# A change to a kernel

A Trainium2 kernel in raw Bass. Each change is traced through the code before it is run; then its result is given, and at the end why.

## The inputs

From the reference program:

~~~python
kernel_name = 'mk_gnn_ffn_d2_gnn_r8_2711c7'
~~~

The reference program's inputs, by name, type and shape:

~~~text
x: float32 [12500, 256]
src: int32 [212500]
dst: int32 [212500]
L0_gnn_W: float32 [256, 256]
L0_gnn_att_src: float32 [4, 64]
L0_gnn_att_dst: float32 [4, 64]
L0_gnn_bias: float32 [256]
L0_ffn_Wr: float32 [256, 8]
L0_ffn_br: float32 [8]
L0_ffn_W1: float32 [8, 256, 256]
L0_ffn_b1: float32 [8, 256]
L0_ffn_g1: float32 [8, 256]
L0_ffn_be1: float32 [8, 256]
L0_ffn_m1: float32 [8, 256]
L0_ffn_v1: float32 [8, 256]
L0_ffn_W2: float32 [8, 256, 256]
L0_ffn_b2: float32 [8, 256]
L0_ffn_g2: float32 [8, 256]
L0_ffn_be2: float32 [8, 256]
L0_ffn_m2: float32 [8, 256]
L0_ffn_v2: float32 [8, 256]
L0_ffn_Wo: float32 [8, 256, 256]
L0_ffn_bo: float32 [8, 256]
L1_gnn_W: float32 [256, 256]
L1_gnn_att_src: float32 [8, 32]
L1_gnn_att_dst: float32 [8, 32]
L1_gnn_bias: float32 [256]
L1_gnn_gamma: float32 [256]
L1_gnn_beta: float32 [256]
L1_ffn_W_gat: float32 [256, 16]
L1_ffn_att_src: float32 [4, 4]
L1_ffn_att_dst: float32 [4, 4]
L1_ffn_b_gat: float32 [16]
L1_ffn_ln_gamma: float32 [16]
L1_ffn_ln_beta: float32 [16]
L1_ffn_W1: float32 [4, 256, 512]
L1_ffn_b1: float32 [4, 512]
L1_ffn_W2: float32 [4, 512, 256]
L1_ffn_b2: float32 [4, 256]
L1_ffn_edge_index: int32 [2, 131072]
~~~

## The kernel

This version passes the check below. Parts that the changes do not touch are left out, as marked.

~~~python
from contextlib import ExitStack
import concourse.bass as bass
from concourse import mybir
ALU = mybir.AluOpType
ACT = mybir.ActivationFunctionType
AX = mybir.AxisListType
F32 = mybir.dt.float32
I32 = mybir.dt.int32
P = 128
NODES, DIM = 12500, 256
NB = -(-NODES // P)
CHUNK = 4
# ... lines 13 to 28 left out
LOT = 4
SPAN = 32
class Ctx:
# ... lines 32 to 44 left out
    def ps(self, name, shape, dt=F32):
        return self.stack.enter_context(self.nc.psum_tensor(f"{self.stage}_{name}", list(shape), dt))
# ... lines 47 to 83 left out
def sort_keys(nc, K, name, src, dst, keys, tag, own, tables):
# ... lines 85 to 91 left out
    assert M == 1 << LB and edges + owned <= M and M % 512 == 0 and PB == 7
# ... lines 93 to 97 left out
    with Ctx(nc, name) as c:
# ... lines 99 to 101 left out
        across = [c.ps(f"across{q}", [P, 4, P]) for q in range(Q)]
        tables.place(c)
        assert tables.SLOTS == PB and tables.LOT == 8
# ... lines 105 to 114 left out
        with nc.Block() as block:
# ... lines 116 to 129 left out
            def _(dve):
# ... lines 131 to 205 left out
                assert now == settled(M) and n == ahead(PB + 1)
# ... lines 207 to 225 left out
class FirstTables:
    SLOTS, LOT, STORES = 7, 8, 4
    def __init__(self, nc, K, name, xin, ws, table, ready):
        self.nc, self.K, self.name, self.ws, self.ready = nc, K, name, ws, ready
        self.xv, self.tv = (t.rearrange("(b p) d -> p b d", p=P) for t in (xin, table))
        self.N = table.shape[0] // P // 2
        self.pairs = [range(s * self.LOT, min(s * self.LOT + self.LOT, self.N)) for s in range(self.SLOTS)]
        assert self.pairs[-1].stop == self.N and len(self.pairs[-1]) > 0
        self.done = [p.stop for p in self.pairs]
    def place(self, c):
        L, C = self.LOT, self.ws.shape[2]
# ... lines 237 to 243 left out
        self.xTp = [c.ps(f"xTp{h}", [P, KC, 2, P]) for h in range(2)]
        self.hp = [c.ps(f"hp{j}", [P, 512]) for j in range(2)]
# ... lines 246 to 265 left out
    def count(self, dve, slot, half):
        nc, mv = self.nc, self.mv[slot % 2]
        pairs = self.pairs[slot][half * self.LOT // 2:(half + 1) * self.LOT // 2]
        for n in pairs:
            dve.wait_ge(self.x_in[n % len(self.x)], 16 * (n // len(self.x) + 1))
            for j in range(2):
                m = nc.vector.bn_stats(self.stats[:, (n % self.LOT) * 2 + j, :], self.x[n % len(self.x)][:, j, :])
        if pairs:
            m.then_inc(self.counted, 1)
            dve.wait_ge(self.counted, sum(len(self.pairs[s]) > h * self.LOT // 2
                                          for s in range(slot + 1) for h in range(2) if (s, h) <= (slot, half)))
            for n in pairs:
                for j in range(2):
                    m = nc.vector.bn_aggr(mv[:, (n % self.LOT) * 2 + j, :], self.stats[:, (n % self.LOT) * 2 + j, :])
            m.then_inc(self.var_ready, len(pairs))
    def scale(self, dve, slot):
        nc, h, w = self.nc, slot % 2, 2 * len(self.pairs[slot])
        if slot >= 2:
            dve.wait_ge(self.xn_ready, self.done[slot - 2])
        dve.wait_ge(self.sd_ready, slot + 1)
        nc.vector.reciprocal(self.rstd[h][:, 0:w, :], self.sd[h][:, 0:w, :]).then_inc(self.inverted, 1)
        dve.wait_ge(self.inverted, slot + 1)
# ... lines 288 to 290 left out
    def even(self, act):
        nc, ST = self.nc, self.STORES
        def root(slot):
            w, h = 2 * len(self.pairs[slot]), slot % 2
            act.wait_ge(self.var_ready, self.done[slot])
            nc.scalar.activation(self.sd[h][:, 0:w, :], self.mv[h][:, 0:w, 1:2], ACT.Sqrt, bias=self.K["eps"][:, 0:1])\
                .then_inc(self.sd_ready, 1)
        def norm(slot):
            h = slot % 2
            act.wait_ge(self.scaled, slot + 1)
            if slot:
                act.wait_ge(self.xT_ready, self.done[slot - 1])
            for n in self.pairs[slot]:
                for j in range(2):
                    q = (n % self.LOT) * 2 + j
                    m = nc.scalar.activation(self.xn[n % self.LOT][:, j, :], self.x[n % len(self.x)][:, j, :],
# ... lines 307 to 322 left out
        for slot, pairs in enumerate(self.pairs):
            if slot + 1 < self.SLOTS:
                root(slot + 1)
# ... lines 326 to 331 left out
            if slot + 1 < self.SLOTS:
                norm(slot + 1)
    def multiply(self, pe, slot):
        nc, pairs = self.nc, self.pairs[slot]
        def turn(n):
# ... lines 337 to 339 left out
            for k in range(KC):
                for j in range(2):
                    mm = nc.tensor.transpose(self.xTp[n % 2][:, k, j, :], self.xn[n % self.LOT][:, j, k * P:(k + 1) * P],
# ... lines 343 to 359 left out
class RouterOrder:
    SLOTS, LOCAL, SEP, PIECES = 6, 4, 32, 7
    def __init__(self, nc, K, c, name, src, dst, sorted_keys, seps, firsts, start, count):
# ... lines 363 to 368 left out
        assert E == P * M and M == 1 << self.LB and M == 2 * CHUNK * P and self.PB == 7
        SEP = self.SEP
        assert M == SEP * SEP and NB % self.PIECES == 0 and NB % 2 == 0
# ... lines 372 to 425 left out
    def turn(self, pe, banks, count):
        pe.wait_ge(self.turn_ready, count)
        for q, bank in enumerate(banks):
            for h in range(4):
                mm = self.nc.tensor.transpose(bank[:, h, :], self.keys[0][:, (4 * q + h) * P:(4 * q + h + 1) * P],
                                              self.K["ident"][:, :])
            mm.then_inc(self.turned, 1)
    def vector(self, dve, banks):
# ... lines 434 to 483 left out
        assert now == 0
# ... lines 485 to 489 left out
        assert spent == self.SLOTS * self.LOCAL
        for j in range(1, self.PB + 1):
            now = j % 2
            for q, bank in enumerate(banks):
                dve.wait_ge(turned, turns + q + 1)
                (keep, turn), (o_keep, o_turn) = flips(j, bank[:, :, :]), flips(j, columns(keys[now], q))
# ... lines 496 to 499 left out
            for slot in range(1, 5):
                for k in range(j - max(2 * slot - 3, 0) - 1, max(j - 2 * slot, -1), -1):
                    exchange(*apart(keys[now], 1 << k), *apart(keys[1 - now], 1 << k))
                if slot == 4:
                    assert now == 0
# ... lines 505 to 507 left out
            for q, bank in enumerate(banks):
                dve.wait_ge(turned, turns + q + 1)
                nc.vector.tensor_copy(columns(keys[now], q), bank[:, :, :]).then_inc(moved, 1)
# ... lines 511 to 518 left out
            assert now == 0
# ... lines 520 to 534 left out
        assert self.PIECES < 2 * self.SLOTS
# ... lines 536 to 575 left out
class EdgeSums:
    G, LAG = 42, 1
    def __init__(self, nc, K, c, cols, H, F, table, sorted_keys, start, count, nodes, made, fill, rsum, endi, has):
        self.nc, self.K, self.cols, self.H, self.table = nc, K, cols, H, table
        self.nodes, self.made = nodes, made
        self.fill, self.rsum, self.sorted_keys, self.start, self.count = fill, rsum, sorted_keys, start, count
        self.W, self.D, self.X = H + F, F // H, 2 * H + F
# ... lines 583 to 585 left out
        assert self.REST > 0 and self.NG % 2 == 0
# ... lines 587 to 607 left out
        assert cols - -(-2 * (cols + 1) // X) >= 2 * self.G
# ... lines 609 to 617 left out
    def split_keys(self, dve):
        nc, cols, has, first, tmpn = self.nc, self.cols, self.has, self.first, self.tmpn
        dst, dstf, inner, before = self.dst, self.dstf, self.lone, self.run
# ... lines 621 to 647 left out
        assert link.n == self.SPLIT
    def span(self, g):
        return (g * self.G, self.G if g < self.NG else self.REST)
    LOTS, AHEAD = 8, 4
    def fetch(self, pool, outputs):
        nc, G = self.nc, self.G
# ... lines 654 to 657 left out
        for g in range(self.NG + 1):
# ... lines 659 to 661 left out
            lots = [col + n * j // self.LOTS for j in range(self.LOTS)]
            for u in range(col, col + n):
                if u in lots:
                    now = g * self.LOTS + lots.index(u) - self.AHEAD
# ... lines 666 to 683 left out
    def highs(self, dve, g, col, n, landed):
        nc, H, W, X = self.nc, self.H, self.W, self.X
# ... lines 686 to 711 left out
        assert link.n == self.HIGHS
    def sums(self, dve, g, col, n):
        nc, H, W, D = self.nc, self.H, self.W, self.D
# ... lines 715 to 728 left out
        assert link.n == self.SUMS
    def finish(self):
        nc, K, H, W, D, X, NG = self.nc, self.K, self.H, self.W, self.D, self.X, self.NG
        col, n = self.span(NG)
        with Ctx(nc, "rf") as c:
            turned = c.ps("turned", [P, 3, P])
            backp = c.ps("backp", [P, 2, W])
# ... lines 736 to 745 left out
            with nc.Block() as block:
# ... lines 747 to 757 left out
                def _(pe):
# ... lines 759 to 763 left out
                    for q, t in enumerate((total, high)):
                        mm = nc.tensor.transpose(backp[:, q, :], t[0:W, 0:P], K["ident"][0:W, 0:W])
# ... lines 766 to 778 left out
                def _(dve):
# ... lines 780 to 807 left out
                    link(copy(wide[:, 1, :], backp[:, 1, :]))
# ... lines 809 to 814 left out
                    link(tt(join[:, 1, :], join[:, 1, :], backp[:, 0, :], ALU.mult))
# ... lines 816 to 818 left out
def edge_layout(nc, K, name, keys, cols, lay, lasts, arena):
    KB = cols // P
    assert keys.shape[1] == cols and KB % 4 == 0
    with Ctx(nc, name) as c:
# ... lines 823 to 831 left out
        before = c.sb("before", [P, 1])
# ... lines 833 to 836 left out
        turnp = [c.ps(f"turnp{j}", [P, 4, P]) for j in range(4)]
        besidep, tallyp, countp = (c.ps(n, [P, 2, P]) for n in ("besidep", "tallyp", "countp"))
# ... lines 839 to 847 left out
        here, there, after = nodef[:, 1:cols + 1], nodef[:, 0:cols], nodef[:, 2:cols + 2]
        with nc.Block() as block:
# ... lines 850 to 870 left out
            def _(pool):
                nc.gpsimd.iota(minus[:, :], [[0, 1]], base=-1, channel_multiplier=1).then_inc(numbered, 1)
                nc.gpsimd.iota(quadi[:, :], [[0, 1]], base=0, channel_multiplier=LOT).then_inc(numbered, 1)
# ... lines 874 to 900 left out
                pe.wait_ge(head_ready, 1)
                for k in range(KB):
                    mm = nc.tensor.matmul(tallyp[:, 0, 0:NB], tiled(srcf)[:, k, :], tiled(pads)[:, k, 0:NB],
                                          start=(k == 0), stop=(k == KB - 1))
                mm.then_inc(tallied, 1)
                pe.wait_ge(tally_ready, 1)
                nc.tensor.matmul(countp[:, 0, 0:NB], upto[:, :], tally[:, :], start=True, stop=True)
                nc.tensor.matmul(countp[:, 1, 0:NB], K["ones"][:, :], tally[:, :], start=True, stop=True)\
                    .then_inc(counted, 1)
            @block.vector
            def _(dve):
                link = Link(dve, ch)
                tt, ts, stt = nc.vector.tensor_tensor, nc.vector.tensor_scalar, nc.vector.scalar_tensor_tensor
                copy = nc.vector.tensor_copy
                ints = keys[:, :].bitcast(I32)
                def take(g):
                    f, k = groups[g]
                    dve.wait_ge(turned, g + 1)
                    copy(views[f][:, k:k + 4, :], turnp[g % 4][:, :, :]).then_inc(taken, 1)
                link(ts(work, ints, NODE_MASK, None, ALU.bitwise_and))
                dve.sem_inc(src_ready, 1)
                link(nc.vector.memset(beside[:, :], 0.0))
                link(copy(beside[:, 1:P + 1], K["ident"][:, :]))
                link(nc.vector.memset(none[:, :], -1.0))
                link(ts(node[:, :], ints, NODE_BITS + 1, NODE_MASK, ALU.arith_shift_right, ALU.bitwise_and))
                link(copy(here, node[:, :]))
                dve.sem_inc(shifted, 1)
                link(ts(last[:, :], tiled(here)[:, :, P - 1], float(NB * P - 1), None, ALU.min))
                dve.sem_inc(reach_ready, 1)
                dve.wait_ge(src_done, 1)
                link(ts(work, node[:, :], P - 1, None, ALU.bitwise_and))
                dve.sem_inc(low_ready, 1)
                link(ts(pads, here, float(NB * P), -4.0 * P, ALU.is_ge, ALU.mult))
                dve.wait_ge(low_done, 1)
                link(stt(out=low, in0=low, scalar=-1.0, in1=pads, op0=ALU.mult, op1=ALU.add))
                dve.sem_inc(mark_ready, 1)
                dve.wait_ge(beside_in, 1)
                link(copy(nodef[:, 0:1], besidep[:, 0, 0:1]))
                link(copy(nodef[:, cols + 1:cols + 2], besidep[:, 0, 1:2]))
                link(nc.vector.memset(nodef[0:1, 0:1], -1.0))
                link(tt(ends[:, :, 0, :], tiled(here), tiled(there), ALU.not_equal))
                link(tt(ends[:, :, 1, :], tiled(here), tiled(after), ALU.not_equal))
                link(nc.vector.tensor_reduce(cont[:, :, :], ends[:, :, :, :], AX.X, ALU.max))
                link(ts(cont[:, :, :], cont[:, :, :], LOW, None, ALU.mult))
                dve.sem_inc(cont_ready, 1)
                for g in range(len(groups) // 2):
                    take(g)
                link(ts(headi[:, 0, :], tiled(node[:, :])[:, :, 0], P - 1, None, ALU.bitwise_and))
                link(ts(headi[:, 1, :], tiled(node[:, :])[:, :, 0], 7, None, ALU.arith_shift_right))
                link(copy(headf[:, :, :], headi[:, :, :]))
                dve.wait_ge(turned, len(groups) // 2)
                for q, t in enumerate((srcf, pads)):
                    link(tt(tiled(t), K["iota"][:, :].unsqueeze(1).to_broadcast([P, KB, P]),
                            headf[:, q, :].unsqueeze(2).to_broadcast([P, KB, P]), ALU.is_equal))
                dve.sem_inc(head_ready, 1)
                dve.wait_ge(numbered, 2)
                link(copy(before[:, :], minus[:, :]))
                link(ts(upto[:, :], K["iota"][:, :], before[:, 0:1], None, ALU.is_gt))
                for g in range(len(groups) // 2, len(groups)):
                    take(g)
                dve.wait_ge(tallied, 1)
                link(copy(tally[:, :], tallyp[:, 0, 0:NB]))
                dve.sem_inc(tally_ready, 1)
                dve.wait_ge(reach_in, 16)
                link(ts(away, reach[:, 0:cols], -1.0, before[:, 0:1], ALU.mult, ALU.add))
                link(ts(away, away, P - 1, None, ALU.bitwise_and))
                link(tt(step, reach[:, 1:cols + 1], reach[:, 0:cols], ALU.subtract))
                link(tt(side[:, :, 1], away, step, ALU.is_ge))
                dve.sem_inc(mark_ready, 1)
                dve.wait_ge(counted, 1)
                link(nc.vector.tensor_tensor_scan(tile[:, :], K["ones"][:, 0:NB], countp[:, 1, 0:NB], -1.0, ALU.mult,
                                                  ALU.add))
                link(tt(tile[:, :], tile[:, :], countp[:, 1, 0:NB], ALU.subtract))
                link(tt(tile[:, :], tile[:, :], countp[:, 0, 0:NB], ALU.add))
                link(copy(tilei[:, :], tile[:, :]))
                link(ts(rank[:, :], tilei[:, :], LOT - 1, None, ALU.bitwise_and))
                link(ts(tilei[:, :], tilei[:, :], 2, 9, ALU.arith_shift_right, ALU.logical_shift_left))
                link(tt(rank[:, :], rank[:, :], tilei[:, :], ALU.bitwise_or))
                assert LOT == 4 and P == 128
                link(tt(lasts, rank[:, :], quadi[:, 0:1].to_broadcast([P, NB]), ALU.bitwise_or))
# ... lines 981 to 992 stand in the diff
        carried = c.sb("carried", [P, W])
        src = [c.sb(f"src{a}", [P, T], I32) for a in range(2)]
        side = [c.sb(f"side{a}", [P, T, 2]) for a in range(2)]
        mark, keep = ([side[a][:, :, q] for a in range(2)] for q in range(2))
        ends = [c.sb(f"ends{a}", [P, 2, P]) for a in range(2)]
        fm, lm = ([ends[a][:, q, :] for a in range(2)] for q in range(2))
        both_cont = [c.sb(f"cont{a}", [P, T, 2]) for a in range(2)]
        cont = [both_cont[a][:, :, :].rearrange("p t q -> p q t") for a in range(2)]
        to = [c.sb(f"to{q}", [P, LOT, P]) for q in range(RING)]
        inn, innt = c.sb("inn", [P, P]), c.sb("innt", [P, T])
        fill, fwd, ad, bwd = (c.sb(n, [P, G, P]) for n in ("fill", "fwd", "ad", "bwd"))
        score, low = c.sb("score", [P, 2, G, P]), c.sb("low", [P, G, P])
        tails, cin = c.sb("tails", [P, 2, G, T]), c.sb("cin", [P, 2, G, T])
        over = c.sb("over", [P, 2, G, T + 1])
        heads, cinb = c.sb("heads", [P, G, T]), c.sb("cinb", [P, G, T])
        passb = c.sb("passb", [P, G, T + 1])
        fixc = c.sb("fixc", [P, G])
# ... lines 1010 to 1016 stand in the diff
             "a_turned", "d_turned", "f_turned", "weighed", "exp_ready", "fix_exp", "fix_ready", "fixed", "corrected",
             "msg_ready", "cleared", "scanned", "picked", "absolute", "to_ready", "summed", "added", "passed"))
        held = [c.sem(f"held{s}") for s in range(HELD)]
        METAS = 1 + P // T + 1
        with nc.Block() as block:
            @block.sync
            def _(sp):
                def load_src(a, k):
                    sp.dma_start(src[a][:, :], lay["srcs"][:, bass.ds(k * T, T)]).then_inc(src_in[a], 16)
                def load_meta(a, k):
                    sp.dma_start(side[a][:, :, :], lay["side"][:, bass.ds(k * T, T), :]).then_inc(meta_in[a], 16)
                    for q in range(P // T):
                        sp.dma_start(ends[a][q * T:(q + 1) * T, :, :].rearrange("t q e -> t (q e)"),
                                     lay["ends"][bass.ds(k * (2 * T * P), 2 * T * P)].rearrange("(t e) -> t e", e=2 * P))\
                          .then_inc(meta_in[a], 16)
                    sp.dma_start(both_cont[a][:, :, :].rearrange("p t q -> p (t q)"),
                                 lay["cont"][bass.ds(k * (2 * T), 2 * T)].partition_broadcast(P))\
                      .then_inc(meta_in[a], 16)
                def again(a, k, turn):
                    sp.wait_ge(landed[a], turn * (16 * T) + 16 * T)
                    load_src(a, k)
                    if k > 2:
                        keep_lots(k - 3, range(LOTS // 2, LOTS))
                        load_meta(1 - a, k - 1)
                    keep_lots(k - 2, range(LOTS // 2))
                def keep_lots(k, lots):
                    for q in lots:
                        sp.wait_ge(added, k * T + (q + 1) * LOT + BANKS)
                        s = q % HELD
                        sp.dma_start(sums[bass.ds((k * LOTS + q) * P, P), :],
                                     now[:, s * LOT:(s + 1) * LOT, :].rearrange("p u w -> p (u w)"))\
                          .then_inc(held[s], 16)
                for a in range(2):
                    load_src(a, a)
                    load_meta(a, a)
                if beside is not None:
                    beside(sp)
                again(0, 2, 0)
                for i in range(N // 2 - 1):
                    again(1, i * 2 + 3, i)
                    again(0, i * 2 + 4, i + 1)
                keep_lots(N - 3, range(LOTS // 2, LOTS))
                load_meta(0, N - 1)
                for k in (N - 2, N - 1):
                    keep_lots(k, range(LOTS))
                for s in range(HELD):
                    sp.wait_ge(held[s], N * LOTS // HELD * 16)
            @block.gpsimd
            def _(pool):
                def gather(a, u):
                    nc.gpsimd.indirect_dma_start(
                        slot[a][:, u, :], None, table,
                        bass.IndirectOffsetOnAxis(ap=src[a][:, u:u + 1], axis=0)).then_inc(landed[a], 16)
                def again(i, r):
                    pool.wait_ge(src_in[r], i * 16 + 32)
                    for q in range(LOTS):
                        pool.wait_ge(summed, i * (2 * T) + r * T + (q + 1) * LOT + RING * LOT)
                        pool.sem_inc(passed, 1)
                        for u in range(LOT):
                            gather(r, q * LOT + u)
                for a in range(2):
                    pool.wait_ge(src_in[a], 16)
                    pool.sem_inc(passed, 1)
                    for u in range(T):
                        gather(a, u)
                for i in range(N // 2 - 1):
                    for r in range(2):
                        again(i, r)
                again(N // 2 - 1, 0)
            @block.scalar
            def _(act):
                def rows_to(a, k, q, turn):
                    act.wait_ge(meta_in[a], turn * (16 * METAS) + 16 * METAS)
                    act.wait_ge(summed, k * T + (q + 1) * LOT)
                    s = q % RING
                    for u in range(LOT):
                        ab = nc.scalar.activation(to[s][:, u, :], K["iota"][:, :], ACT.Abs,
                                                  bias=mark[a][:, q * LOT + u:q * LOT + u + 1])
                    ab.then_inc(absolute, 1)
                    act.wait_ge(absolute, k * LOTS + q + 1)
                    nc.scalar.activation(to[s][:, :, :], to[s][:, :, :], ACT.Relu, bias=K["ones"][:, 0:1], scale=-1.0)\
# ... lines 1098 to 1106 stand in the diff
                    act.wait_ge(landed[a], turn * (16 * T) + 16 * T)
                    act.wait_ge(weighed, k * STEPS)
                    nc.scalar.copy(asrc[:, :, :], slot[a][:, :, AC].rearrange("p t h -> p h t")).then_inc(picked, 1)
                def early(a, k, turn):
                    rows_to(a, k, 0, turn)
                    weights(a, k)
                    for q in range(1, LOTS // 2 + 1):
                        rows_to(a, k, q, turn)
                def late(a, k, turn):
                    for q in range(LOTS // 2 + 1, LOTS):
                        rows_to(a, k, q, turn)
                act.sem_inc(summed, RING * LOT)
                pick(0, 0, 0)
                early(0, 0, 0)
                for i in range(N // 2 - 1):
                    pick(1, i * 2 + 1, i)
                    late(0, i * 2, i)
                    early(1, i * 2 + 1, i)
                    pick(0, i * 2 + 2, i + 1)
                    late(1, i * 2 + 1, i)
                    early(0, i * 2 + 2, i + 1)
                pick(1, N - 2, N // 2 - 1)
                late(0, N - 3, N // 2 - 1)
                early(1, N - 2, N // 2 - 1)
                late(1, N - 2, N // 2 - 1)
                pick(0, N - 1, N // 2)
                early(0, N - 1, N // 2)
                late(0, N - 1, N // 2)
            @block.tensor
            def _(pe):
                def turn_in(k):
                    pe.wait_ge(picked, k + 1)
                    for g in range(2 * G):
                        mm = nc.tensor.transpose(inp[:, g * P:(g + 1) * P],
                                                 asrc[:, 4 * g:4 * g + 4, :].rearrange("p h t -> p (h t)"),
                                                 K["ident"][:, :])
                    mm.then_inc(a_turned, 1)
                def turn_back(k):
                    pe.wait_ge(weighed, k * STEPS + 17)
                    for g in range(G):
                        mm = nc.tensor.transpose(backp[:, g * P:(g + 1) * P], low[:, g, :], K["ident"][:, :])
                    mm.then_inc(d_turned, 1)
                    pe.wait_ge(weighed, k * STEPS + 19)
                    for g in range(G):
                        mm = nc.tensor.transpose(firstp[0:1, g * P:(g + 1) * P], fixc[:, g:g + 1], K["ident"][:, :])
                    mm.then_inc(f_turned, 1)
                def correct(k):
                    pe.wait_ge(to_ready, k * LOTS + 1)
                    pe.wait_ge(fix_ready, k + 1)
                    nc.tensor.matmul(fixp[:, 0:H], to[0][0:1, 0, :], fix[0:1, :], start=True, stop=True)\
                      .then_inc(fixed, 1)
                def add_up(a, k, u):
# ... lines 1159 to 1165 stand in the diff
                        add_up(a, k, u)
                        if u == 1:
                            correct(k)
                def both(b, a, k):
                    turn_in(k)
                    for u in range(HEAD, T):
                        if u == HEAD + 15:
                            turn_back(k)
                        add_up(b, k - 1, u)
                    early(a, k)
                turn_in(0)
                turn_back(0)
                early(0, 0)
                for i in range(N // 2 - 1):
                    both(0, 1, i * 2 + 1)
                    both(1, 0, i * 2 + 2)
                both(0, 1, N - 2)
                for u in range(HEAD, T):
                    add_up(1, N - 2, u)
                turn_in(N - 1)
                turn_back(N - 1)
                early(0, N - 1)
                for u in range(HEAD, T):
                    add_up(0, N - 1, u)
            @block.vector
            def _(dve):
                tt, stt, ts = nc.vector.tensor_tensor, nc.vector.scalar_tensor_tensor, nc.vector.tensor_scalar
                scan, turn32 = nc.vector.tensor_tensor_scan, nc.vector.transpose
                back = lambda x: x[:, ::-1]
                wide = lambda x: x.rearrange("p q g e -> p (q g e)")
                def weigh(s, a, k, turn):
                    done = lambda n: dve.wait_ge(weighed, k * STEPS + n)
                    halved = lambda n: dve.wait_ge(scanned, k * 5 + n)
                    if s == 0:
                        dve.wait_ge(meta_in[a], turn * (16 * METAS) + 16 * METAS)
                        nc.vector.tensor_copy(over[:, :, :, 0:1], over[:, :, :, T:T + 1]).then_inc(weighed, 1)
                        ts(innt[:, :], cont[a][:, 0, :], 0.0, None, ALU.is_equal).then_inc(weighed, 1)
                        ts(inn[:, :], fm[a], 0.0, None, ALU.is_equal).then_inc(weighed, 1)
                        dve.wait_ge(a_turned, k + 1)
                        for g in range(G):
                            m = stt(out=fill[:, g, :], in0=fm[a], scalar=0.0, in1=inp[:, (G + g) * P:(G + g + 1) * P],
                                    op0=ALU.is_lt, op1=ALU.mult)
                        m.then_inc(weighed, 1)
                    elif s == 1:
                        for g in range(G):
                            m = scan(fwd[:, g, :], fm[a], inp[:, g * P:(g + 1) * P], LOW, ALU.add, ALU.max)
                        m.then_inc(weighed, 1)
                        done(4)
                        for g in range(G):
                            m = scan(ad[:, g, :], inn[:, :], fill[:, g, :], 0.0, ALU.mult, ALU.add)
                        m.then_inc(weighed, 1)
                    elif s == 2:
                        done(6)
                        for q, x in enumerate((fwd, ad)):
                            for g in range(G):
                                m = turn32(tails[:, q, g, :], x[:, g, P - T:P])
                        m.then_inc(weighed, 1)
                    elif s == 3:
                        done(7)
                        for g in range(G):
                            m = scan(over[:, 0, g, 1:T + 1], cont[a][:, 0, :], tails[:, 0, g, :], over[:, 0, g, 0:1],
                                     ALU.add, ALU.max)
                        for g in range(G):
                            m = scan(over[:, 1, g, 1:T + 1], innt[:, :], tails[:, 1, g, :], over[:, 1, g, 0:1],
                                     ALU.mult, ALU.add)
                        m.then_inc(weighed, 1)
                    elif s == 4:
                        done(8)
                        for q in range(2):
                            for g in range(G):
                                m = turn32(cin[:, q, g, :], over[:, q, g, 0:T])
                        m.then_inc(weighed, 1)
                    elif s == 5:
                        done(9)
                        for g in range(G):
                            m = scan(fwd[:, g, :], fm[a], fwd[:, g, :], cin[:, 0, g, T - 1:T], ALU.add, ALU.max)
                        m.then_inc(scanned, 1)
                        for g in range(G):
                            m = scan(ad[:, g, :], inn[:, :], fill[:, g, :], cin[:, 1, g, T - 1:T], ALU.mult, ALU.add)
                        m.then_inc(weighed, 1)
                    elif s == 6:
                        halved(1)
                        for g in range(G):
                            m = scan(back(bwd[:, g, :]), back(lm[a]), back(fwd[:, g, :]), LOW, ALU.add, ALU.max)
                        m.then_inc(scanned, 1)
                        done(10)
                        tt(score[:, 0, :, :], inp[:, 0:G * P].rearrange("p (g e) -> p g e", e=P), ad[:, :, :], ALU.add)\
                            .then_inc(weighed, 1)
                    elif s == 7:
                        halved(2)
                        for g in range(G):
                            m = turn32(heads[:, g, :], bwd[:, g, 0:T])
                        m.then_inc(scanned, 1)
                    elif s == 8:
                        halved(3)
                        for g in range(G):
                            m = scan(back(passb[:, g, 0:T]), back(cont[a][:, 1, :]), back(heads[:, g, :]), LOW, ALU.add,
                                     ALU.max)
                        m.then_inc(scanned, 1)
                    elif s == 9:
                        halved(4)
                        for g in range(G):
                            m = turn32(cinb[:, g, :], passb[:, g, 1:T + 1])
                        m.then_inc(scanned, 1)
                    elif s == 10:
                        halved(5)
                        for g in range(G):
                            m = scan(back(bwd[:, g, :]), back(lm[a]), back(fwd[:, g, :]), cinb[:, g, 0:1],
                                     ALU.add, ALU.max)
                        m.then_inc(weighed, 1)
                    elif s == 11:
                        done(12)
                        tt(score[:, 1, :, :], bwd[:, :, :], ad[:, :, :], ALU.add).then_inc(weighed, 1)
                        stt(out=fixc[:, :], in0=cin[:, 0, :, T - 1], scalar=fm[a][:, 0:1], in1=ad[:, :, 0],
                            op0=ALU.add, op1=ALU.add).then_inc(weighed, 1)
                    elif s == 12:
                        done(14)
                        stt(out=wide(score[:, :, :, :]), in0=wide(score[:, :, :, :]), scalar=SLOPE,
                            in1=wide(score[:, :, :, :]), op0=ALU.mult, op1=ALU.max).then_inc(weighed, 1)
                        stt(out=fixc[:, :], in0=fixc[:, :], scalar=SLOPE, in1=fixc[:, :], op0=ALU.mult, op1=ALU.max)\
                            .then_inc(weighed, 1)
                    elif s == 13:
                        done(16)
                        tt(low[:, :, :], score[:, 0, :, :], score[:, 1, :, :], ALU.subtract).then_inc(weighed, 1)
                        tt(fixc[:, :], fixc[:, :], score[:, 1, :, 0], ALU.subtract).then_inc(weighed, 1)
                    elif s == 14:
                        done(18)
                        ts(fixc[:, :], fixc[:, :], FLOOR, None, ALU.max).then_inc(weighed, 1)
                    elif s == 17:
                        dve.wait_ge(fix_exp, k + 1)
                        ts(fix[0:1, :], fix[0:1, :], -1.0, None, ALU.add).then_inc(fix_ready, 1)
                def message(a, k, u):
                    if u == 0:
                        dve.wait_ge(exp_ready, k + 1)
                    dve.wait_ge(added, k * T + u - LEAD + BANKS)
                    m = slot[a][:, u, 0:DIM].rearrange("p (h d) -> p h d", h=H)
                    tt(m, m, slot[a][:, u, WC].unsqueeze(2).to_broadcast([P, H, D]), ALU.mult).then_inc(msg_ready, 1)
                def add(a, k, u, alone=False):
                    before = now[:, (u - 1) % (HELD * LOT), :]
                    if u == 0 or alone:
                        dve.wait_ge(added, k * T + u + BANKS)
                    if u == 0:
                        dve.wait_ge(fixed, k + 1)
                        for cs, w in ((slice(0, DIM), D), (WC, 1)):
                            m = stt(out=carried[:, cs].rearrange("p (h d) -> p h d", h=H),
                                    in0=fixp[:, 0:H].unsqueeze(2).to_broadcast([P, H, w]), scalar=1.0,
                                    in1=before[:, cs].rearrange("p (h d) -> p h d", h=H), op0=ALU.add, op1=ALU.mult)
                        m.then_inc(corrected, 1)
                        dve.wait_ge(corrected, k + 1)
                        before = carried[:, :]
                    if u % LOT == 0:
                        s = u // LOT % HELD
                        if u // LOT < HELD:
                            if k > 0:
                                dve.wait_ge(held[s], k * (LOTS // HELD * 16))
                        else:
# ... lines 1322 to 1328 stand in the diff
                        if u == 1:
                            weigh(17, a, k, None)
                        if u >= LEAD:
                            add(a, k, u - LEAD)
                def both(o, a, k, turn):
                    for s in range(HEAD):
                        weigh(s, a, k, turn)
                        message(o, k - 1, HEAD + s)
                        add(o, k - 1, HEAD - LEAD + s)
                    for u in range(LEAD):
                        message(a, k, u)
                        if u == 1:
                            weigh(17, a, k, None)
                        add(o, k - 1, T - LEAD + u)
                    for u in range(LEAD, HEAD):
                        message(a, k, u)
                        add(a, k, u - LEAD)
                nc.vector.memset(now[:, HELD * LOT - 1, :], 0.0).then_inc(added, BANKS)
                nc.vector.memset(passb[:, :, T:T + 1], LOW).then_inc(cleared, 1)
                nc.vector.memset(over[:, 0, :, T:T + 1], LOW).then_inc(cleared, 1)
                nc.vector.memset(over[:, 1, :, T:T + 1], 0.0).then_inc(cleared, 1)
                dve.wait_ge(cleared, 3)
                for s in range(HEAD):
                    weigh(s, 0, 0, 0)
                early(0, 0)
                for i in range(N // 2 - 1):
                    both(0, 1, i * 2 + 1, i)
                    both(1, 0, i * 2 + 2, i + 1)
                both(0, 1, N - 2, N // 2 - 1)
                for u in range(HEAD, T):
                    message(1, N - 2, u)
                    add(1, N - 2, u - LEAD)
                for u in range(T - LEAD, T):
                    add(1, N - 2, u, True)
                for s in range(HEAD):
                    weigh(s, 0, N - 1, N // 2)
                early(0, N - 1)
                for u in range(HEAD, T):
                    message(0, N - 1, u)
                    add(0, N - 1, u - LEAD)
                for u in range(T - LEAD, T):
                    add(0, N - 1, u, True)
class Sums:
    def __init__(self, nc, c, sums, lasts, acc):
        self.nc, self.rows, self.lasts, self.acc = nc, sums.rearrange("r (u w) -> (r u) w", u=LOT), lasts, acc
        self.arrived = [c.sem(f"sums_arrived{s}") for s in range(2)]
        self.ready = c.sem("sums_ready")
        self.b, self.n, self.due = 0, 0, [0, 0]
    def fetch(self, pool, blocks):
        s = self.n % 2
        if self.n >= 2:
            pool.wait_ge(self.arrived[s], self.due[s])
        for b in range(self.b, self.b + blocks):
            self.nc.gpsimd.indirect_dma_start(self.acc[:, b, :], None, self.rows,
                                              bass.IndirectOffsetOnAxis(ap=self.lasts[:, b:b + 1], axis=0))\
                .then_inc(self.arrived[s], 16)
        self.b, self.n, self.due[s] = self.b + blocks, self.n + 1, self.due[s] + 16 * blocks
    def fetch_now(self, pool, blocks):
        self.fetch(pool, blocks)
        s = (self.n - 1) % 2
        pool.wait_ge(self.arrived[s], self.due[s])
        pool.sem_inc(self.ready, 1)
    def landed(self, eng, n, blocks):
        eng.wait_ge(self.arrived[n % 2], 16 * blocks * (n // 2 + 1))
def begin(nc, c, x, xp, arena, fill, layers):
    extra = ROWS - NODES
    copied = c.sem("x_copied")
    zero = arena[:, 0:extra * DIM // 100]
    take = extra * DIM // 100
    blank = fill.rearrange("(p c) w -> p (c w)", p=P)
    part = blank.shape[1] // 8
    assert part <= take
    with Ctx(nc, "begin") as s:
        loaded, cleared, ch = s.sem("loaded"), s.sem("cleared"), s.sem("ch")
        work = []
        for w, att_src, att_dst, ws, at in layers:
            F = w.shape[1]
            att, prod = arena[:, take:take + 2 * F], arena[:, take + 2 * F:take + (2 + KC) * F]
            work.append((w, att_src, att_dst, ws, at, F, att.rearrange("p (q f) -> p q f", q=2),
                         prod.rearrange("p (k f) -> p k f", k=KC)))
# ... lines 1409 to 1437 left out
def node_tables(nc, K, name, xin, ws, table, bias):
    N, XS, HS = NB // 2, 4, 4
    assert NB % 2 == 0
    C, TW = ws.shape[2], table.shape[1]
    with Ctx(nc, name) as c:
# ... lines 1443 to 1452 left out
        xTp = [c.ps(f"xTp{h}", [P, KC, 2, P]) for h in range(2)]
        hp = [[c.ps(f"hp{h}{j}", [P, 512]) for j in range(2)] for h in range(2)]
# ... lines 1455 to 1575 left out
def finish_and_route(nc, K, name, acc, H, xin, xout, gamma, ws, table, keep, arena, sums, start, count, fill):
    D = DIM // H
    N, R, AHEAD, LATE = NB // 2, 4, 10, 8
    C, TW = ws.shape[2], table.shape[1]
    assert NB % 2 == 0 and TW == C
    with Ctx(nc, name) as c:
# ... lines 1582 to 1597 left out
        xTp = [c.ps(f"xTp{h}", [P, KC, 2, P]) for h in range(2)]
        hp = [c.ps(f"hp{h}", [P, 2, C]) for h in range(2)]
# ... lines 1600 to 1794 left out
def mixing_weights(nc, c, name, arena, wr, br, w1, b1, bn1, w2, b2, bn2, wo, bo):
# ... lines 1796 to 1808 left out
    def issue(sp):
        with nc.allow_non_contiguous_dma("features of a parameter go to the partitions"):
# ... lines 1811 to 1816 left out
def mix_experts(nc, K, name, acc, H, bias, xin, xout, beta, lifted, w, order, spare, sums):
# ... lines 1818 to 1823 left out
    LINKS, XLINKS, AHEAD = 6, 6, 2
    with Ctx(nc, name) as c:
# ... lines 1826 to 1836 left out
        h1p = [c.ps(f"h1p{m}", [P, NT]) for m in range(KC)]
        h2p = [c.ps(f"h2p{m}", [P, NT]) for m in range(KC)]
        yp = [c.ps(f"yp{m}", [P, 2, DIM]) for m in range(2)]
        tp = [c.ps(f"tp{m}", [P, CHUNK, P]) for m in range(2)]
# ... lines 1841 to 1850 left out
        with nc.Block() as block:
# ... lines 1852 to 1868 left out
            def _(pool):
# ... lines 1870 to 1888 left out
                assert sums.b == NB
# ... lines 1890 to 1896 left out
                assert order.chunks + 6 == NCH - 1
# ... lines 1898 to 2012 left out
            def _(dve):
# ... lines 2014 to 2026 left out
                def normal(i, J=CHUNK):
# ... lines 2028 to 2041 left out
                    assert link.n == XLINKS
                def step(i, J, later, looped=False):
# ... lines 2044 to 2082 left out
                    assert link.n == LINKS
                assert NE == order.SLOTS + 2
# ... lines 2085 to 2095 left out
                assert next(ordering, True)
def expert_weights(nc, c, name, arena, w1, b1, w2, b2):
# ... lines 2098 to 2112 left out
    def issue(sp):
        with nc.allow_non_contiguous_dma("features of a bias go to the partitions"):
# ... lines 2115 to 2117 left out
def expert_outputs(nc, K, name, xin, z, w, edges, room):
# ... lines 2119 to 2127 left out
    with Ctx(nc, name) as c:
# ... lines 2129 to 2133 left out
        hp = [c.ps(f"hp{m}", [P, NT]) for m in range(HC)]
        yp = [c.ps(f"yp{m}", [P, 2, DIM]) for m in range(2)]
        tp = [c.ps(f"tp{m}", [P, CHUNK, P]) for m in range(2)]
# ... lines 2137 to 2142 left out
        with nc.Block() as block:
# ... lines 2144 to 2171 left out
            def _(pool):
                assert edges.LOTS == 2 * NE and (edges.NG + 1) * edges.LOTS - 1 - edges.AHEAD <= (NCH - 1) * 2 * NE + LAST // 2 * NE
# ... lines 2174 to 2248 left out
            def _(dve):
# ... lines 2250 to 2253 left out
                def normal(i, J=CHUNK):
# ... lines 2255 to 2259 left out
                    assert link.n == LINKS
# ... lines 2261 to 2278 left out
                assert NE == 4
# ... lines 2280 to 2288 left out
def choose_and_sum(nc, K, name, rsum, endi, has, H, NE, asn, adn, hn, bias, gamma, beta, xin, z, out, arena):
    F, X = H * NE, 2 * H + H * NE
    PARTS = ((0, 8), (8, 24), (24, 56), (56, NB))
    N, XS, YS, DS, LATE = NB // 2, 12, 4, 2, 2
    REST = NODES - (NB - 1) * P
    assert NB % 2 == 0 and REST > 0 and all(a % 2 == 0 for a, _ in PARTS)
    with Ctx(nc, name) as c:
# ... lines 2296 to 2312 left out
        rest = [c.ps(f"rest{s}", [P, 2, DIM]) for s in range(YS)]
# ... lines 2314 to 2486 left out
def gnn_two_layers(nc, a, out):
    def dram(name, shape, dt=F32):
        return nc.dram_tensor(name, shape, dt).ap()
    with Ctx(nc, "k") as c:
# ... lines 2491 to 2493 left out
        H, NE = a["L1_ffn_att_src"].shape
# ... lines 2495 to 2515 left out
        assert RE == P * rcols
# ... lines 2517 to 2520 left out
        tiles = -(-most // SPAN) * SPAN
        cols = slots = 1 << (-(-E // P) + NB - 1).bit_length()
        assert tiles <= cols and cols % P == 0
# ... lines 2524 to 2527 left out
        sums = [dram(f"sums{q}", (tiles // LOT * P, LOT * (DIM + heads[q]))) for q in range(2)]
# ... lines 2529 to 2534 left out
        with Ctx(nc, "g0") as g:
            acc = g.sb("acc", [P, NB, DIM + heads[0]])
            sum_messages(nc, K, "g0sm", tiles, heads[0], htab[0], lay, sums[0],
# ... lines 2538 to 2546 left out
        with Ctx(nc, "g1") as g:
            node_tables(nc, K, "g1nt", xs[2], wide[1], htab[1], a["L1_gnn_bias"])
            acc = g.sb("acc", [P, NB, DIM + heads[1]])
            sum_messages(nc, K, "g1sm", tiles, heads[1], htab[1], lay, sums[1],
# ... lines 2551 to 2589 left out
~~~

## The check

Each version is built for the chip and then run in the instruction-level simulator with its race detector on. The run must end, and the outputs must be finite and agree with the reference within bounds. A version can fail by a data race, a semaphore race, a deadlock, NaN or inf, wrong values, a read of memory that it has not written, or a refusal by the build. The simulator fills memory that was never written with NaN and refuses most reads of bytes that still belong to an earlier tile. The race detector takes semaphore waits and drains, with what follows from them, as order. Queue order serves between TensorE's matmuls and transposes, except in the row-tile case below; on another engine it does not order a compute instruction's write after an earlier compute instruction's read, whatever the distance. It also counts as data races, when nothing orders them, two engines on one PSUM bank and 32-partition quadrant, reads included; two matmuls from different row tiles of one tiling mode into one bank and quadrant; and two Pool instructions in which different Q7 cores both read or both write the same 16 partitions, the cores being counted from each operand's start partition. A wait on an engine's compute instruction covers its earlier compute instructions. Most reads of SBUF or PSUM bytes last written under another tensor's name are refused, padding included.

## Change 1, to the kernel above

~~~diff
--- before.py
+++ after.py
@@ -981,12 +981,12 @@
 def sum_messages(nc, K, name, tiles, H, table, lay, sums, room, beside):
     W, R, D, G, T = DIM + H, DIM + 2 * H, DIM // H, H // 4, SPAN
     N = tiles // T
-    LOTS, LEAD, BANKS, RING = T // LOT, 3, 4, 4
+    LOTS, LEAD, BANKS, RING = T // LOT, 5, 6, 4
     HEAD = T // 2
     STEPS = 19
     WC, AC = slice(DIM, DIM + H), slice(DIM, DIM + 2 * H)
     HELD = 4
-    assert tiles % T == 0 and N % 2 == 1 and H % 4 == 0 and T % BANKS == 0 and LOTS % RING == 0 and LOTS % HELD == 0
+    assert tiles % T == 0 and N % 2 == 1 and H % 4 == 0 and LOTS % RING == 0 and LOTS % HELD == 0
     with Ctx(nc, name) as c:
         slot = [room[:, a * T * R:(a + 1) * T * R].rearrange("p (t r) -> p t r", r=R) for a in range(2)]
         now = room[:, 2 * T * R:2 * T * R + HELD * LOT * W].rearrange("p (s w) -> p s w", w=W)
@@ -1010,7 +1010,10 @@
         asrc = c.sb("asrc", [P, 2 * H, T])
         fix = c.sb("fix", [1, H])
         sump = [c.ps(f"sump{j}", [P, 512]) for j in range(BANKS)]
-        inp, backp, firstp, fixp = (c.ps(n, [P, 512]) for n in ("inp", "backp", "firstp", "fixp"))
+        inp, both = (c.ps(n, [P, 512]) for n in ("inp", "both"))
+        backp, firstp = both[:, 0:G * P], both[:, G * P:2 * G * P]
+        fixp = both[:, 512 - H:512]
+        bank = lambda k, u: sump[(k * T + u) % BANKS][:, 0:W]
         src_in, meta_in, landed = ([c.sem(f"{n}{a}") for a in range(2)] for n in ("src_in", "meta_in", "landed"))
         (a_turned, d_turned, f_turned, weighed, exp_ready, fix_exp, fix_ready, fixed, corrected, msg_ready, cleared,
          scanned, picked, absolute, to_ready, summed, added, passed) = (c.sem(n) for n in (
@@ -1098,9 +1101,9 @@
                       .then_inc(to_ready, 1)
                 def weights(a, k):
                     act.wait_ge(d_turned, k + 1)
+                    act.wait_ge(f_turned, k + 1)
                     nc.scalar.activation(slot[a][:, :, WC], backp[:, 0:G * P].rearrange("p (h t) -> p t h", t=T),
                                          ACT.Exp).then_inc(exp_ready, 1)
-                    act.wait_ge(f_turned, k + 1)
                     nc.scalar.activation(fix[0:1, :], firstp[0:1, 0:G * P].rearrange("p (h t) -> p h t", t=T)[:, :, 0],
                                          ACT.Exp).then_inc(fix_exp, 1)
                 def pick(a, k, turn):
@@ -1159,7 +1162,7 @@
                     if u % LOT == 0:
                         pe.wait_ge(to_ready, k * LOTS + u // LOT + 1)
                     pe.wait_ge(msg_ready, k * T + u + 1)
-                    nc.tensor.matmul(sump[u % BANKS][:, 0:W], to[u // LOT % RING][:, u % LOT, :], slot[a][:, u, 0:W],
+                    nc.tensor.matmul(bank(k, u), to[u // LOT % RING][:, u % LOT, :], slot[a][:, u, 0:W],
                                      start=True, stop=True).then_inc(summed, 1)
                 def early(a, k):
                     for u in range(HEAD):
@@ -1322,7 +1325,7 @@
                             dve.wait_ge(held[s], k * (LOTS // HELD * 16) + 16 * (u // LOT // HELD))
                     dve.wait_ge(summed, k * T + u + 1 + RING * LOT)
                     stt(out=now[:, u % (HELD * LOT), :], in0=before, scalar=keep[a][:, u:u + 1],
-                        in1=sump[u % BANKS][:, 0:W], op0=ALU.mult, op1=ALU.add).then_inc(added, 1)
+                        in1=bank(k, u), op0=ALU.mult, op1=ALU.add).then_inc(added, 1)
                 def early(a, k):
                     for u in range(HEAD):
                         message(a, k, u)
~~~

### Trace

1. The diff, in order.
   - Constants: LEAD goes 3 to 5 and BANKS 4 to 6. The assertion `T % BANKS == 0` is dropped.
   - PSUM: `sump` becomes six tensors. `inp` stays, and `backp`, `firstp` and `fixp` become views of one tensor `both`. A lambda `bank(k, u)` indexes by `(k * T + u) % BANKS`.
   - `weights`: the wait on `f_turned` moves ahead of the first Exp.
   - `add_up`: the output becomes `bank(k, u)`.
   - `add`: `in1` becomes `bank(k, u)`.

2. Space. Each `[P, 512]` F32 tensor is 2048 bytes per partition, one bank. Before: 4 + 4 = 8. After: 6 + `inp` + `both` = 8. The Trainium skill's PSUM page gives 8 banks, so it fits exactly. No SBUF tensor changes.

3. Names. Is the tensor `both` lost to the functions called `both`? `def both(b, a, k)` and `def both(o, a, k, turn)` are local to the engine functions. `backp`, `firstp` and `fixp` were already taken as views outside them. No clash.

4. View widths. G = H // 4, and `inp` holds 2·G·128 columns in 512, so G is 1 or 2; which heads are used stands in omitted lines.
   - G = 1, H = 4: `backp` 0:128, `firstp` 128:256, `fixp` 508:512.
   - G = 2, H = 8: `backp` 0:256, `firstp` 256:512, `fixp` 504:512. So `fixp` lies over the tail of `firstp` on partition 0.
   Does that overlap spoil values? It depends on time order, taken next.

5. Sharing one bank: PE, ACT and DVE all touch `both`. The chain for chunk k:
   - PE `turn_back(k)`: waits `weighed, k * STEPS + 17`, writes `backp`, increments `d_turned`; waits +19, writes `firstp`, increments `f_turned`.
   - ACT `weights`: waits for both counts at k + 1, then reads `backp` and then `firstp` (`fix_exp`). With the moved wait, the read of `backp` cannot meet the `firstp` transposes.
   - DVE `weigh(17)`: waits `fix_exp, k + 1`, increments `fix_ready`.
   - PE `correct(k)`: waits `fix_ready, k + 1`, then writes `fixp`. Both ACT reads are therefore finished, the first being covered by the later one's increment.
   - DVE `add(a, k, 0)`: waits `fixed, k + 1`, reads `fixp` twice.
   - PE `turn_back(k + 1)`: waits weighed (k+1)·19 + 17, which `weigh(13)` of chunk k + 1 supplies. DVE issues it after `add(k, 0)`, and a wait on that instruction covers the earlier reads.
   For k = 0 the bank has no earlier user in this stage. For k = N - 1 the same waits hold. The three engines alternate, every handover with a wait. The overlap at H = 8 is harmless: `firstp` is consumed before `fixp` is written, `fixp` before the next `firstp`.

6. Could a start flag in the shared bank destroy something? The PSUM page says it clears bits, not data, over the bank and quadrants. `fixp` is a single `start=True, stop=True` matmul and the transposes accumulate nothing, so no open group loses its bits. The K = 1 matmul starts at partition 0, as do the K = 128 transposes; they are not different row tiles of one tiling mode.

7. Moved wait: can `f_turned` before `exp_ready` close a cycle? `f_turned` needs weighed +19, from s = 14. In `both`, s = 14 sits among `message(o, k-1, 30)` and `add(o, k-1, 25)`. PE has `add_up` 16..30 ahead of `turn_back` at u = 31, so `summed` for 25 arrives. Nothing up to s = 15 waits for `exp_ready` of chunk k; the first is `message(a, k, 0)`. ACT's preceding `rows_to(a, k, 0)` waits summed k·32 + 4, of which 16 are preset: real matmuls k·32 − 12, long issued. No cycle.

8. Six-bank ring. `message(a, k, u)` waits `added, k * T + u - LEAD + BANKS`. The memset gives 6 in advance, so this proves adds through global index k·32 + u − 6. The matmul of index g = k·32 + u writes bank g % 6, last read by add g − 6, and PE waits `msg_ready` g + 1. So 6 = LEAD + 1 is just enough.
   - First: k = 0, u = 0 waits 1 (preset 6); u = 5 waits 6; u = 6 waits 7, i.e. add 0 done, and bank 0 returns.
   - Middle: k = 1, u = 0: g = 32, bank 2, previous user 26 (26 % 6 = 2). Wait 32 − 5 + 6 = 33 covers 27 adds, indices 0..26. Exact.
   - Last: chunk N − 1 starts after the `alone` adds, so its early waits are already met.
   With 32 % 6 = 2, a local `u % BANKS` would break at chunk ends; the writer and the reader both use the global index, so the dropped assertion is not needed.

9. DVE loops with LEAD 5. `early`: adds 0..10. `both`: first loop `HEAD - LEAD + s` = 11..26, second `T - LEAD + u` = 27..31, third 0..10. Every index appears once. After the final `both`, u = 16..31 gives adds 11..26, then `range(27, 32)` with `alone`. Is the chain `before = now[u-1]` ordered? Just before `add(u)` stands `message(u + 5)`, waiting u + 6 counts, so add u − 1 is done; u = 0 and `alone` have their own wait.

10. Does the later `add(k, 0)` block `correct`? `add(k, 0)` now follows `message` 5; `weigh(17)` follows `message` 1. PE issues `add_up` 0 and 1, then `correct`, whose `fix_ready` came earlier in DVE order. Messages 2..5 need no result of `correct`. It proceeds.

11. Stores. `keep_lots` waits `k * T + (q + 1) * LOT + BANKS`, which follows BANKS = 6 exactly. `add(k, 0)` waits for lot 4 of k − 1, stored in `again` of chunk k + 2 after `landed` of chunk k; those gathers depend on matmuls of chunk k − 2. `load_meta` for a chunk comes after every add of two chunks before. No reversed dependence appears with the longer lead.

12. Weighing. The riskiest new access is the `fixp` matmul in the bank that ACT reads; `pe.wait_ge(fix_ready, k + 1)` closes it. The ring holds with equality, 6 = 5 + 1, and the global index agrees on both sides. No fault is found; a pass is forecast.

Verdict before the run: it passes the check (chance of passing: 91 in 100).

### Result

The version passed the check. It also gave the right result on a Trainium2 chip.

## Why change 1 passed

A near version failed with a data race:

~~~text
PsumBankConflict: PSUM bank conflict (core 0): Activation READ(g0sm_both) and the earlier PE WRITE(g0sm_both) both use PSUM bank 7, partitions 0-31, and nothing orders them: the earlier instruction is PE instruction #672 and engine Activation is only synchronized with PE instructions through #671.
Prior Instruction I-14366 :  PE Matmult wait:S[g0sm_weighed]>=19 out=[dt.float32@g0sm_both_set+256:[[512, 1], [1, 128]]] in=[dt.float32@k_ident_set:[[128, 128], [1, 128]], dt.float32@g0sm_fixc_set:[[1, 128], [1, 1]]] start_tensor_calc=True stop_tensor_calc=True is_transpose=True tile_size=(128, 32) tile_position=(0, 0)  update:S[g0sm_f_turned]++1
[cut]
~~~

From that version to this one:

~~~diff
--- before.py
+++ after.py
@@ -1012,6 +1012,6 @@
         sump = [c.ps(f"sump{j}", [P, 512]) for j in range(BANKS)]
         inp, both = (c.ps(n, [P, 512]) for n in ("inp", "both"))
-        backp, firstp = both[:, 0:G * P], both[:, 256:512]
-        fixp = sump[0][:, 448:448 + H]
+        backp, firstp = both[:, 0:G * P], both[:, G * P:2 * G * P]
+        fixp = both[:, 512 - H:512]
         bank = lambda k, u: sump[(k * T + u) % BANKS][:, 0:W]
         src_in, meta_in, landed = ([c.sem(f"{n}{a}") for a in range(2)] for n in ("src_in", "meta_in", "landed"))
@@ -1102,7 +1102,7 @@
                 def weights(a, k):
                     act.wait_ge(d_turned, k + 1)
+                    act.wait_ge(f_turned, k + 1)
                     nc.scalar.activation(slot[a][:, :, WC], backp[:, 0:G * P].rearrange("p (h t) -> p t h", t=T),
                                          ACT.Exp).then_inc(exp_ready, 1)
-                    act.wait_ge(f_turned, k + 1)
                     nc.scalar.activation(fix[0:1, :], firstp[0:1, 0:G * P].rearrange("p (h t) -> p h t", t=T)[:, :, 0],
                                          ACT.Exp).then_inc(fix_exp, 1)
~~~

The place most easily broken is the PSUM tensor `both`, now written by PE and read by ACT and DVE. The Trainium skill's PSUM page and the check give the rule: two engines on one bank and 32-partition quadrant must be ordered, even at disjoint columns.

In the near version `weights` waited only for `d_turned` before the Exp that reads `backp`, and for `f_turned` after it. The message names an Activation read of `g0sm_both` and PE instruction #672, the transpose that increments `f_turned`, with Activation synchronized only through #671. The later instruction is cut off; it is likely that first Exp. Separate tensors protected this pair in the original kernel.

Here `act.wait_ge(f_turned, k + 1)` stands before both Exps, so the `firstp` transposes are finished when ACT reads. After that `fix_exp` → `weigh(17)` → `fix_ready` puts `correct(k)` behind both reads, and `fixed` puts it before the DVE reads. `turn_back(k + 1)` waits for counts that DVE gives after `add(k, 0)`.

The six-bank ring also holds, with equality: `message` waits `k * T + u - LEAD + BANKS`, which proves adds through global index g − 6, the last user of bank g % 6. Writer and reader both use `bank(k, u)`.

The trace in hindsight. Step 5 decided it: it follows every handover on `both` and names the moved `f_turned` wait as what keeps the `backp` read clear of the `firstp` transposes, the pair the near version raced on. Steps 7 to 11 recount correctly, among them the wait of 33 at k = 1, u = 0, which covers adds 0..26. Step 4 left the head count to lines left out; the near message puts the transpose that increments `f_turned` at column 256, where that version's `firstp` began, so G = 1 in `g0sm`, and the overlap of `fixp` with `firstp` does not arise there. Step 2's exact fit of 8 banks and step 7's doubt about a cycle are settled by the build and the run.

To carry over. When PSUM tensors are merged into one bank, check each engine's read against every other engine's write to any column of that bank, and see that the two are ordered: by a wait for the write before the read or, as with `fixp` here, by a wait for the read before the write.
